# A change to a kernel

A Trainium2 kernel in raw Bass. Each change is traced through the code before it is run; then its result is given, and at the end why.

## The inputs

From the reference program:

~~~python
kernel_name = 'mk_decoder_postln_d1_seqx_r4_3ec612'
~~~

The reference program's inputs, by name, type and shape:

~~~text
x: float32 [8, 256, 256]
ctx_1024: float32 [8, 256, 256]
L0_attn_w_qkv: float32 [256, 768]
L0_attn_b_qkv: float32 [768]
L0_attn_w_proj: float32 [256, 256]
L0_attn_b_proj: float32 [256]
L0_xattn_Wq: float32 [256, 256]
L0_xattn_Wk: float32 [256, 256]
L0_xattn_Wv: float32 [256, 256]
L0_xattn_gru_wih: float32 [768, 256]
L0_xattn_gru_whh: float32 [768, 256]
L0_xattn_gru_bih: float32 [768]
L0_xattn_gru_bhh: float32 [768]
L0_xattn_slot_norm_w: float32 [256]
L0_xattn_input_norm_w: float32 [256]
L0_ffn_expert_sel: float32 [16, 256]
L0_ffn_keys: float32 [16, 256, 64]
L0_ffn_values: float32 [16, 64, 256]
L0_ffn_route_scale: float32 [1]
~~~

## The kernel

This version passes the check below. Parts that the changes do not touch are left out, as marked.

~~~python
from contextlib import ExitStack
import concourse.bass as bass
from concourse import mybir
F32, F32R, BF16 = mybir.dt.float32, mybir.dt.float32r, mybir.dt.bfloat16
ALU = mybir.AluOpType
ACT = mybir.ActivationFunctionType
AX = mybir.AxisListType
B, T, D = 8, 256, 256
P = 128
H, DH = 16, 16
NT = T // P
NC = D // P
G3 = 3 * D
NE, EH, TOPK = 16, 64, 4
NH = NE * EH // P
ITERS = 3
PAIRS = B // 2
LN_EPS, RMS_EPS = 1e-5, 1e-6
MASKED = -1e30
HI, LO = 0, 1
# ... lines 21 to 24 left out
LEAD = 4
TAIL = 8
K_ROWS = 2 * 3 * DH
# ... lines 28 to 34 left out
def after(engine, signal, count):
    if count > 0:
        engine.wait_ge(signal, count)
def decoder_layer(nc, x, xT, ctx, w_qkv, w_proj, wq, wk, wv, wihT, whhT, eselT, keys, values, cols, lines, out):
    stack = ExitStack()
    with stack:
        def sb(name, shape, dt=F32, where=stack):
            return where.enter_context(nc.sbuf_tensor(name, shape, dt))
        def sem(name):
            return stack.enter_context(nc.semaphore(name))
        events = []
        passed = sem("passed")
        def event(name, per, step=1):
            events.append((sem(name), per * step))
            return events[-1][0]
        ident = sb("ident", [P, P])
# ... lines 51 to 56 left out
        qk_w_hl = sb("qk_w_hl", [P, 2, NC, D], F32R)
        v_w_hl = sb("v_w_hl", [P, 2, NC, G3], F32R)
        whhT_hl = sb("whhT_hl", [P, 2, NC, G3], F32R)
        eselT_hl = sb("eselT_hl", [P, 2, NC, NE], F32R)
        cols_sb = sb("cols_sb", [P, 21])
        lines_sb = sb("lines_sb", [P, 2, D])
        bq_col, bih_col, bhh_col = cols_sb[:, 0:4], cols_sb[:, 4:10], cols_sb[:, 10:16]
        slot_col, input_col, route_col = cols_sb[:, 16:18], cols_sb[:, 18:20], cols_sb[:, 20:21]
        bv_row, bp_row = lines_sb[:, 0, :], lines_sb[:, 1, :]
        brz_col = sb("brz_col", [P, 4])
        x1T = sb("x1T", [P, NC, B * T])
        s1 = ExitStack()
        sa = ExitStack()
        wqkv_hl = sb("wqkv_hl", [P, 2, 3, NC, D], F32R, where=sa)
        xT_in = sb("xT_in", [P, NC, 2 * T], where=sa)
        xT_hl = sb("xT_hl", [P, 2, NC, 2 * T], F32R, where=sa)
        q_hl = sb("q_hl", [P, 2, 2, NC, T], F32R, where=sa)
        k_hl = sb("k_hl", [P, 2, 2, NC, T], F32R, where=sa)
# ... lines 75 to 91 left out
        q_op = sb("q_op", [K_ROWS + 1, 2, 2, H // 2, T], F32R, where=sq_op)
# ... lines 93 to 106 left out
        k_op = sb("k_op", [K_ROWS + 1, 2, H // 2, T], F32R, where=s1)
# ... lines 108 to 117 left out
        st_wq = sb("st_wq", [P, NC, D], where=s0)
        st_wk = sb("st_wk", [P, NC, D], where=s0)
        st_wv = sb("st_wv", [P, NC, D], where=s0)
        st_ihT = sb("st_ihT", [P, NC, G3], where=s0)
        st_hhT = sb("st_hhT", [P, NC, G3], where=s0)
        st_esel = sb("st_esel", [P, NC, NE], where=s0)
# ... lines 124 to 153 left out
        gate = sb("gate", [P, NT, NE])
        gsum = sb("gsum", [P, NT])
# ... lines 156 to 161 stand in the diff
        s_inv = sb("s_inv", [P, 2, NT], where=s2)
        tot = sb("tot", [P, T], where=s2)
# ... lines 164 to 170 left out
        bank = [stack.enter_context(nc.psum_tensor(f"bank{n}", [P, 512], F32)) for n in range(8)]
        def halves(b):
            return bank[b][:, :].rearrange("p (a n) -> p a n", a=2)
        w_in = [sem(f"w_in{n}") for n in range(9)]
        consts = sem("consts")
        prep_mm = sem("prep_mm")
        prep_act = sem("prep_act")
        prep_pool = sem("prep_pool")
        prep_dve = sem("prep_dve")
        ffn_in, ffn_hi, ffn_lo = sem("ffn_in"), sem("ffn_hi"), sem("ffn_lo")
        x_arr = [sem(f"x_arr{j}") for j in range(2)]
        xT_arr, xT_hi, xT_lo = sem("xT_arr"), sem("xT_hi"), sem("xT_lo")
        xr_ok = sem("xr_ok")
# ... lines 184 to 189 stand in the diff
        neg_mm, neg_ok = sem("neg_mm"), sem("neg_ok")
        neg_in = [sem(f"neg_in{h}") for h in range(2)]
        t_mm, exp_ok, sel_ok, pv_mm = sem("t_mm"), sem("exp_ok"), sem("sel_ok"), sem("pv_mm")
        a_ok, yT_mm, inv_ok, yn_ok = sem("a_ok"), sem("yT_mm"), sem("inv_ok"), sem("yn_ok")
        y_mm, y_hi, y_lo = sem("y_mm"), sem("y_hi"), sem("y_lo")
        pr_mm, u1_ok = sem("pr_mm"), sem("u1_ok")
        ln1, var1, rstd1, x1_ok = sem("ln1"), sem("var1"), sem("rstd1"), sem("x1_ok")
        x1T_mm, x1T_ok = sem("x1T_mm"), sem("x1T_ok")
# ... lines 198 to 223 left out
        cross_chain, expert_chain = sem("cross_chain"), sem("expert_chain")
# ... lines 225 to 228 left out
        BESIDE = {(0, 0): [("neg", 4, 1), ("k", 2, 2)], (0, 1): [("k", 2, 3)], (1, 1): [("yT", 2, -1)],
                  (2, 0): [("neg", 4, 2), ("v", 2, 2)], (2, 1): [("y", 2, -1)],
                  (3, 0): [("x1T", 2, -2)], (3, 1): [("pr", 2, -1)],
# ... lines 232 to 238 stand in the diff
            work = []
            for name, per, first in BESIDE.get((place, third), ()):
                low, high = BOUNDS[name]
                if low <= per * period + first < high:
# ... lines 243 to 246 left out
        for quad in QUADS_AND_TAIL:
            for third in range(3):
                for name, n in beside(quad, third):
                    turn += turn % 2 == 0 and (name, n) == ("x1T", B - 1)
                    for part in range(2 if name == "yT" else 1):
                        b = 6 + turn % 2
                        BESIDE_BANK[name, n, part], BESIDE_FREE[name, n, part] = b, freed[b]
                        freed[b] = {"neg": (neg_ok, n + 1), "k": (k_lo, n + 1), "q": (q_lo, n + 1), "v": (v_ok, n + 1),
# ... lines 255 to 260 stand in the diff
            return jobs + [(("vg", 3 * j + g), vg[g], vg_lo, 6, 6 + 3 * j + g + 1) for g in range(3)]
        def front(u):
# ... lines 263 to 301 left out
        def bank_free(jobs, i, key, final=False):
            at = [job[0] for job in jobs].index(key)
# ... lines 304 to 308 left out
        def split3(pe, dst, left, right, first, last):
            for n, (a, b) in enumerate(PASSES):
                mm = pe.matmul(dst, left(a), right(b), start=first and n == 0, stop=last and n == 2,
                               skip_group_check=True)
            return mm
# ... lines 314 to 319 left out
        def f32(ap):
            return ap.bitcast(F32)
        block = stack.enter_context(nc.Block())
        @block.sync
        def _(sp):
            def rows(w, n):
                return w.rearrange("(c p) n -> p c n", p=P)
# ... lines 327 to 329 left out
            def load_xT(pair):
                after(sp, xT_lo, 2 * pair)
                sp.dma_start(xT_in[:, :, :], rows(xT[pair, :, :], NC)).then_inc(xT_arr, 16)
            def rows_of(mem, n):
                return mem[n, :, :, :].rearrange("s (a d) w -> s d a w", a=3)
            def write_q(pair, b):
                sp.wait_ge(q_lo, 2 * pair + 2)
                dst = rows_of(q_rows, 2 * pair + b)
                hi = f32(q_hl[:, HI, b, :, :]).rearrange("p c t -> p (c t)")
                for part in range(2):
                    sp.dma_start(dst[:, :, part, :], hi).then_inc(rows_out[b], 16)
                sp.dma_start(dst[:, :, 2, :], f32(q_hl[:, LO, b, :, :]).rearrange("p c t -> p (c t)")).then_inc(rows_out[b], 16)
            def write_k(pair, b):
                sp.wait_ge(k_lo, 2 * pair + 2)
                dst = rows_of(k_rows, 2 * pair + b)
                hi = f32(k_hl[:, HI, b, :, :]).rearrange("p c t -> p (c t)")
                for part in range(0, 3, 2):
# ... lines 347 to 353 stand in the diff
                    sp.dma_start(f32(q_op[48 * e:48 * e + 48, n % 2, e, pairs, :]).rearrange("p q t -> p (q t)"),
                                 q_rows[n, :, :, :].rearrange("(s e) r w -> e r s w", e=2)[e, :, 2 * half:2 * half + 2, :]
                                 ).then_inc(ops_in[n % 2][half], 16)
                sp.dma_start(f32(k_op[0:K_ROWS, n % 2, pairs, :]).rearrange("p q t -> p (q t)"),
                             k_rows[n, :, :, :].rearrange("(s e) r w -> (e r) s w", e=2)[:, 2 * half:2 * half + 2, :]
                             ).then_inc(ops_in[n % 2][half], 16)
            def maxima(hh):
                n, half = hh // 2, hh % 2
                sp.wait_ge(neg_ok, hh + 1)
                for e in range(2):
                    sp.dma_start(f32(q_op[K_ROWS:K_ROWS + 1, n % 2, e, 4 * half:4 * half + 4, :]),
# ... lines 365 to 372 stand in the diff
            sp.dma_start(lines_sb[:, :, :], lines.rearrange("p (a n) -> p a n", a=2)).then_inc(w_in[4], 16)
            sp.dma_start(st_wv[:, :, :], rows(wv, NC)).then_inc(w_in[6], 16)
            sp.dma_start(st_ihT[:, :, :], rows(wihT, NC)).then_inc(w_in[6], 16)
# ... lines 376 to 388 stand in the diff
            for quad in QUADS_AND_TAIL:
                period, place = divmod(quad, 8)
                if 0 <= quad < QUADS - 8:
                    for signal, count in events[quad::QUADS - 8]:
                        sp.sem_inc(signal, count)
                if quad == QUADS - 10:
# ... lines 395 to 401 stand in the diff
                    if 2 <= 2 * period < B:
                        load_x(2 * period)
                elif place == 1 and 1 <= period + 1 < PAIRS:
                    write_k(period + 1, 0)
# ... lines 406 to 408 left out
                elif place == 3 and 1 <= period + 1 < PAIRS:
                    write_k(period + 1, 1)
                elif place == 4:
                    if 2 <= 2 * period + 2 < B:
                        operands(2 * period + 2, 1)
# ... lines 414 to 421 stand in the diff
                if quad % 2 == 0 and 0 <= quad // 2 + 1 < 2 * B:
                    maxima(quad // 2 + 1)
# ... lines 424 to 431 left out
            sp.dma_start(st_keys[:, :, :], rows(keys, NC)).then_inc(ffn_in, 16)
            sp.dma_start(st_values[:, :, :], rows(values, NH)).then_inc(ffn_in, 16)
# ... lines 434 to 440 left out
            for j in range(2):
                sp.wait_ge(stored[j], 16 * (PAIRS + 1))
        @block.gpsimd
        def _(pool):
            pool.memset(mean_col[:, :], 1.0 / D).then_inc(consts, 1)
            pool.memset(ident[:, :], 0.0).then_inc(consts, 1)
            pool.memset(mask32[:, :], 0.0).then_inc(consts, 1)
            pool.wait_ge(consts, 3)
            pool.affine_select(out=ident[:, :], in_=ident[:, :], compare_op=ALU.not_equal, fill=1.0,
                               base=0, pattern=[[-1, P]], channel_multiplier=1).then_inc(consts, 1)
            pool.affine_select(out=mask32[:, :], in_=mask32[:, :], compare_op=ALU.is_ge, fill=MASKED,
                               base=0, pattern=[[-1, P]], channel_multiplier=1).then_inc(consts, 1)
            pool.wait_ge(consts, 5)
            pool.tensor_copy(ident16[:, :], ident[:, :]).then_inc(consts, 1)
# ... lines 455 to 471 stand in the diff
            def text_lo(piece):
                pool.wait_ge(xT_hi, piece + 1)
                pool.tensor_tensor(xT_hl[:, LO, piece % 2, :], xT_in[:, piece % 2, :], f32(xT_hl[:, HI, piece % 2, :]),
                                   ALU.subtract).then_inc(xT_lo, 1)
# ... lines 476 to 480 left out
            def causal(tile, quad, third):
                pool.wait_ge(exp_ok, 3 * quad + third + 1)
# ... lines 483 to 491 left out
            def next_slots_lo(i, j):
                pool.wait_ge(sl_hi, due(UNITS, i, UNITS + j + 1))
                pool.tensor_tensor(slots_hl[:, j, LO, :, :], x1T[:, :, bass.ds((i + 1) * (2 * T) + j * T, T)],
                                   f32(slots_hl[:, j, HI, :, :]), ALU.subtract).then_inc(sl_lo, 1)
# ... lines 496 to 499 left out
            def first_context(quad):
# ... lines 501 to 505 left out
                    next_slots_lo(-1, 1)
                elif quad == QUADS + 2:
# ... lines 508 to 514 stand in the diff
                period, place = divmod(quad, 8)
                if place == 5 and 1 <= period + 2 < PAIRS:
                    text_lo(2 * (period + 2))
# ... lines 518 to 531 left out
                first_context(quad)
            pool.wait_ge(x1T_ok, B)
# ... lines 534 to 545 stand in the diff
                    j = u % 2
                    pool.wait_ge(at_hi, due(UNITS, i, u + 1))
                    pool.tensor_tensor(attn_hl[:, j, LO, :, :], attn[:, j, :, :],
                                                    f32(attn_hl[:, j, HI, :, :]), ALU.subtract).then_inc(at_lo, 1)
                for u in range(UNITS):
# ... lines 551 to 560 left out
                    if last and u < 4:
                        part, staged = ((keys_hl, st_keys), (values_hl, st_values))[u // 2]
                        half = slice(u % 2 * (NC if u < 2 else NH) // 2, (u % 2 + 1) * (NC if u < 2 else NH) // 2)
# ... lines 564 to 575 left out
            def experts(i, first=False):
                for j in range(2):
                    for g in range(4):
                        n = 4 * j + g
                        pool.wait_ge(h_hi, due(8, i, n + 1))
                        pool.tensor_tensor(hid_hl[:, j, LO, 2 * g:2 * g + 2, :], hid[:, g, :, :],
                                           f32(hid_hl[:, j, HI, 2 * g:2 * g + 2, :]), ALU.subtract).then_inc(h_lo, 1)
# ... lines 583 to 590 left out
        def _(act):
            def copy(dst, src, **kw):
                return act.activation(dst, src, ACT.Copy, **kw)
            act.wait_ge(consts, 1)
# ... lines 595 to 613 stand in the diff
                copy(negT[:, hh % 2, :], bank[BESIDE_BANK["neg", hh, 0]][0:8, 0:T]).then_inc(neg_ok, 1)
            def exps(quad, third):
                act.wait_ge(t_mm, 3 * quad + third + 1)
                after(act, pv_mm, quad - 2)
# ... lines 618 to 620 left out
            def heads_out(n, half):
                act.wait_ge(pv_mm, 4 * n + 2 * half + 2)
                after(act, yT_mm, 2 * n)
                copy(a_sb[:, half, :], bank[4 + half][:, :]).then_inc(a_ok, 1)
# ... lines 625 to 668 left out
            def scale(i, u):
                act.wait_ge(rb_mm, due(UNITS, i, u + 1))
                copy(rs_bc[:, u % 2, :], bank[1][:, 0:T]).then_inc(rb_ok, 1)
# ... lines 672 to 678 left out
            def attn_hi(i, u):
                j = u % 2
                act.wait_ge(at_ok, due(UNITS, i, u + 1))
                copy(attn_hl[:, j, HI, :, :], attn[:, j, :, :]).then_inc(at_hi, 1)
# ... lines 683 to 689 stand in the diff
                elif quad == QUADS - 4:
                    context_text_hi(-1, 0, True)
                    copy(slots_hl[:, 0, HI, :, :], next_text(-1, 0)).then_inc(sl_hi, 1)
# ... lines 693 to 699 left out
                elif quad == QUADS:
                    context_values_hi(-1, 0, 2, True)
                    context_text_hi(-1, 1, True)
                    copy(slots_hl[:, 1, HI, :, :], next_text(-1, 1)).then_inc(sl_hi, 1)
# ... lines 704 to 711 left out
                elif quad == QUADS + 4:
                    scale(-1, UNITS)
                    soft(-1, UNITS)
                elif quad == QUADS + 7:
# ... lines 716 to 746 stand in the diff
                    act.wait_ge(prep_pool, 1)
                for third in range(3):
                    key = place, third
                    if place % 2 == 0 and third == 1 and 0 <= quad // 2 + 1 < 2 * B:
# ... lines 751 to 787 left out
            def cross(i, last=False):
# ... lines 789 to 812 left out
                for u in range(UNITS):
# ... lines 814 to 826 left out
                        context_squares(i, 1)
                    if last and u < 4:
# ... lines 829 to 835 stand in the diff
                    if u + 1 < UNITS:
                        attn_hi(i, u + 1)
# ... lines 838 to 916 left out
        def _(dve):
            def sub_hi(dst, src, hi):
                return dve.tensor_tensor(dst, src, f32(hi), ALU.subtract)
            prep = [0]
            def step(ins):
                ins.then_inc(prep_dve, 1)
                prep[0] += 1
                dve.wait_ge(prep_dve, prep[0])
# ... lines 925 to 930 stand in the diff
                                         ALU.add, ALU.subtract).then_inc(lo, 1)
            def queries_lo(n, b):
                operand_lo(n, q_hl, bq_col[:, n % 2:n % 2 + 1], q_hi, q_lo, b)
            def keys_lo(n, b):
                operand_lo(n, k_hl, bq_col[:, NC + n % 2:NC + n % 2 + 1], k_hi, k_lo, b)
            def values_out(n, b):
                dve.wait_ge(v_mm, n + 1)
                after(dve, pv_mm, 4 * (n - 2))
                for t in range(NT):
                    r = dve.tensor_tensor(v_aug[:, n % 3, t, :, 0:DH], halves(b)[:, t, :].rearrange("p (h d) -> p h d", d=DH),
                                          bv_row[:, :].rearrange("p (h d) -> p h d", d=DH), ALU.add)
                r.then_inc(v_ok, 1)
            def maxima(quad, third):
                hh, s2 = quad // 2, quad % 2
                fill = 3 * quad + third
# ... lines 946 to 974 left out
                dve.tensor_tensor(u1[:, n % 2, :, :], halves(BESIDE_BANK["pr", n, 0]), x_in[:, n % 2, :, :], ALU.add).then_inc(u1_ok, 1)
# ... lines 976 to 999 left out
            def context_keys_lo(r, j, first=False):
                dve.wait_ge(kT_hi, due(2, r, 2 + j + 1))
                src = halves(context_bank(("kT", j), first))
                for c in range(NC):
                    ins = dve.scalar_tensor_tensor(kT_hl[:, j, LO, c, :], src[:, c, :], slot_col[:, c:c + 1],
                                                   f32(kT_hl[:, j, HI, c, :]), ALU.mult, ALU.subtract)
                ins.then_inc(kT_lo, 1)
            def context_values_lo(r, j, g, first=False):
                dve.wait_ge(vg_hi, due(6, r, 6 + 3 * j + g + 1))
                src = halves(context_bank(("vg", 3 * j + g), first))
                for row, size, t in VG_ROWS[g]:
                    rows = slice(2 * g + row, 2 * g + row + size)
                    ins = dve.scalar_tensor_tensor(vg_hl[:, j, LO, rows, :], src[:, row:row + size, :], c_rs[:, j, t:t + 1],
# ... lines 1013 to 1052 left out
            def first_context(quad):
# ... lines 1054 to 1077 left out
                    soft(-1, UNITS)
                elif quad == QUADS + 5:
                    soft_sum(-1, UNITS)
# ... lines 1081 to 1125 stand in the diff
                        keys_lo(2 * period + 2, BESIDE_BANK["k", 2 * period + 2, 0])
                    elif key == (0, 2) and 2 <= 2 * period + 3 < B:
                        keys_lo(2 * period + 3, BESIDE_BANK["k", 2 * period + 3, 0])
                    elif key == (1, 0) and 0 <= 2 * period - 2 < B:
# ... lines 1130 to 1135 left out
                    elif key == (2, 1) and 1 <= 2 * period + 2 < B:
                        values_out(2 * period + 2, BESIDE_BANK["v", 2 * period + 2, 0])
                    elif key == (2, 2) and 0 <= 2 * period - 1 < B:
                        heads_lo(2 * period - 1)
                    elif key == (3, 2) and 0 <= 2 * period - 1 < B:
# ... lines 1141 to 1147 stand in the diff
                    elif key == (5, 2) and 0 <= 2 * period < B:
                        inverse_sums(2 * period)
                        heads(2 * period, 0)
                    elif key == (6, 0) and 0 <= 2 * period < B:
# ... lines 1152 to 1354 left out
        def _(pe):
            def project(b, n, pair, which):
                for c in range(NC):
                    mm = split3(pe, bank[b][:, :], lambda a: wqkv_hl[:, a, which, c, n * P:(n + 1) * P],
                                lambda a: xT_hl[:, a, c, :], c == 0, c == 1)
                return mm
            def values_of(b, n):
                j = n % 2
                for t in range(NT):
                    at = j * T + t * P
                    for c in range(NC):
                        mm = split3(pe, halves(b)[:, t, :], lambda a: xT_hl[:, a, c, at:at + P],
                                    lambda a: wqkv_hl[:, a, 2, c, :], c == 0, c == 1)
                mm.then_inc(v_mm, 1)
# ... lines 1369 to 1376 stand in the diff
                        for e in range(2):
                            pe.matmul(bank[b][:, (2 * c + e) * P:(2 * c + e + 1) * P], q_op[0:K_ROWS, n % 2, e, pair_of(quad, c), 0:P],
                                      k_op[0:K_ROWS, n % 2, pair_of(quad, c), 0:P], start=c + e == 0, stop=False, skip_group_check=True)
                    mm = pe.matmul(bank[b][:, :].rearrange("p (h n) -> p h n", h=4), ident16[:, :], mask16[:, :, :],
# ... lines 1381 to 1388 left out
            def turned(quad, third):
                n, fill = quad // 4, 3 * quad + third
# ... lines 1391 to 1533 left out
            def first_context(quad):
# ... lines 1535 to 1558 left out
                elif quad == QUADS + 4:
                    scales(-1, UNITS, True)
# ... lines 1561 to 1596 stand in the diff
                        heads(quad - 1)
                    for name, n in beside(quad, third):
# ... lines 1599 to 1624 left out
            def cross(i, last=False):
# ... lines 1626 to 1650 left out
                for u in range(UNITS):
# ... lines 1652 to 1658 left out
                        context_text(i, 0)
                    if u + 1 < UNITS:
# ... lines 1661 to 1667 stand in the diff
                            transpose4(pe, FIRST_TEXT[j], lambda t, c: x2[:, j * NT + t, c * P:(c + 1) * P]).then_inc(tT_mm, 1)
                    if u == 4 and not last:
# ... lines 1670 to 1778 left out
~~~

## The check

Each version is built for the chip and then run in the instruction-level simulator with its race detector on. The run must end, and the outputs must be finite and agree with the reference within bounds. A version can fail by a data race, a semaphore race, a deadlock, NaN or inf, wrong values, a read of memory that it has not written, or a refusal by the build. The simulator fills memory that was never written with NaN and refuses most reads of bytes that still belong to an earlier tile.

## Change 1, to the kernel above

~~~diff
--- before.py
+++ after.py
@@ -156,6 +156,10 @@
         ginv = sb("ginv", [P, NT])
         gateT_hl = sb("gateT_hl", [P, 2, T], F32R)
         spread = sb("spread", [P, NH, P], F32R)
+        sp0 = ExitStack()
+        spot = sb("spot", [P, 6, K_ROWS], F32R, where=sp0)
+        spot_col = sb("spot_col", [P, 2, DH], where=sp0)
+        sp0.close()
         s2 = ExitStack()
         s_max = sb("s_max", [P, 2, NT], where=s2)
         s_sum = sb("s_sum", [P, 2, NT], where=s2)
@@ -184,6 +188,9 @@
         q_mm, q_hi, q_lo = sem("q_mm"), sem("q_hi"), sem("q_lo")
         k_mm, k_hi, k_lo = sem("k_mm"), sem("k_hi"), sem("k_lo")
         v_mm, v_ok = sem("v_mm"), sem("v_ok")
+        xT_first = [sem(f"xT_first{b}") for b in range(2)]
+        spot_in, spot_ok = sem("spot_in"), sem("spot_ok")
+        set_mm, set_q, set_k = sem("set_mm"), sem("set_q"), sem("set_k")
         rows_out = [sem(f"rows_out{b}") for b in range(2)]
         ops_in = [[sem(f"ops_in{b}{h}") for h in range(2)] for b in range(2)]
         n_mm, max_ok = sem("n_mm"), sem("max_ok")
@@ -232,7 +239,7 @@
                   (4, 0): [("neg", 4, 3), ("v", 2, 3)], (5, 1): [("yT", 2, 0)],
                   (6, 0): [("neg", 4, 4), ("q", 2, 4)], (6, 1): [("y", 2, 0)],
                   (7, 0): [("x1T", 2, -1), ("q", 2, 5)], (7, 1): [("pr", 2, 0)]}
-        BOUNDS = {"neg": (0, 16), "k": (2, 8), "q": (2, 8), "v": (1, 8), "yT": (0, 8), "y": (0, 8), "pr": (0, 8), "x1T": (0, 8)}
+        BOUNDS = {"neg": (0, 16), "k": (2, 8), "q": (2, 8), "v": (2, 8), "yT": (0, 8), "y": (0, 8), "pr": (0, 8), "x1T": (0, 8)}
         QUADS_AND_TAIL = range(-LEAD, QUADS + TAIL)
         def beside(quad, third):
             period, place = divmod(quad, 8)
@@ -255,6 +262,8 @@
                                     "yT": (yn_ok, 2 * n + part + 1), "y": (y_lo, n + 1), "pr": (u1_ok, n + 1),
                                     "x1T": (x1T_ok, n + 1)}[name]
                         turn += 1
+        def set_bank(n, use):
+            return 2 + (3 * n + use) % 4
         def context(j):
             cT, kT, *vg = ((0, 1, 3, 2, 0), (1, 0, 3, 6, 7))[j]
             jobs = [(("cT", j), cT, cT_lo, 2, 2 + j + 1), (("kT", j), kT, kT_lo, 2, 2 + j + 1)]
@@ -347,7 +356,7 @@
                     sp.dma_start(dst[:, :, part, :], hi).then_inc(rows_out[b], 16)
                 sp.dma_start(dst[:, :, 1, :], f32(k_hl[:, LO, b, :, :]).rearrange("p c t -> p (c t)")).then_inc(rows_out[b], 16)
             def operands(n, half):
-                sp.wait_ge(rows_out[n % 2], 16 * 6 * (n // 2 + 1))
+                sp.wait_ge(rows_out[n % 2], 16 * 6 * (n // 2))
                 after(sp, t_mm, 3 * (4 * (n - 2) + 2 * half + 2))
                 pairs = slice(4 * half, 4 * half + 4)
                 for e in range(2):
@@ -365,8 +374,9 @@
                                  f32(negT[4 * e:4 * e + 4, hh % 2, :])).then_inc(neg_in[hh % 2], 16)
             sp.dma_start(cols_sb[:, :], cols).then_inc(w_in[0], 16)
             sp.dma_start(st_qkv[:, 0, :, :], rows(w_qkv[0, :, :], NC)).then_inc(w_in[1], 16)
-            load_xT(0)
+            sp.dma_start(xT_in[:, :, 0:T], rows(xT[0, :, :], NC)[:, :, 0:T]).then_inc(xT_first[0], 16)
             sp.dma_start(st_qkv[:, 1, :, :], rows(w_qkv[1, :, :], NC)).then_inc(w_in[2], 16)
+            sp.dma_start(xT_in[:, :, T:], rows(xT[0, :, :], NC)[:, :, T:]).then_inc(xT_first[1], 16)
             sp.dma_start(st_qkv[:, 2, :, :], rows(w_qkv[2, :, :], NC)).then_inc(w_in[3], 16)
             sp.dma_start(st_wk[:, :, :], rows(wk, NC)).then_inc(w_in[5], 16)
             sp.dma_start(st_wq[:, :, :], rows(wq, NC)).then_inc(w_in[5], 16)
@@ -376,13 +386,6 @@
             sp.dma_start(st_hhT[:, :, :], rows(whhT, NC)).then_inc(w_in[7], 16)
             sp.dma_start(st_proj[:, :, :], rows(w_proj, NC)).then_inc(w_in[8], 16)
             sp.dma_start(st_esel[:, :, :], rows(eselT, NC)).then_inc(w_in[8], 16)
-            write_q(0, 0)
-            write_k(0, 0)
-            sp.wait_ge(consts, 15)
-            operands(0, 0)
-            operands(0, 1)
-            write_q(0, 1)
-            write_k(0, 1)
             load_xT(1)
             load_x(0)
             load_x(1)
@@ -395,7 +398,7 @@
                     for j in range(2):
                         sp.dma_start(c_in[:, j, :, :], ctx[j, :, :].rearrange("(t p) d -> p t d", p=P)).then_inc(c_arr[j], 16)
                 if place == 0:
-                    if 1 <= 2 * period + 1 < B:
+                    if 3 <= 2 * period + 1 < B:
                         operands(2 * period + 1, 1)
                     if 1 <= period + 1 < PAIRS:
                         write_q(period + 1, 0)
@@ -414,8 +417,7 @@
                     if 2 <= 2 * period + 1 < B:
                         load_x(2 * period + 1)
                 elif place == 6:
-                    if 1 <= 2 * period + 3 < B:
-                        after(sp, consts, 17 if period == -1 else 0)
+                    if 3 <= 2 * period + 3 < B:
                         operands(2 * period + 3, 0)
                     if 2 <= period + 3 < PAIRS:
                         load_xT(period + 3)
@@ -455,17 +457,26 @@
             for e in range(4):
                 pool.tensor_copy(mask16[:, e, :], mask32[:, :]).then_inc(consts, 1)
             pool.memset(half_neg[:, :], -0.5).then_inc(consts, 1)
+            pool.memset(f32(spot[:, :, :]), 0.0).then_inc(consts, 1)
+            pool.wait_ge(consts, 12)
+            pool.wait_ge(spot_in, 1)
+            def rows_of_part(kind, e, part):
+                at = 3 * DH * e + DH * part
+                pool.tensor_copy(spot[:, kind, at:at + DH], spot_col[:, e, :]).then_inc(spot_ok, 1)
             for e in range(2):
-                pool.memset(f32(q_op[:, 0, e, :, :]), 0.0).then_inc(consts, 1)
-            pool.wait_ge(consts, 13)
+                for part in range(2):
+                    rows_of_part(e, e, part)
+                rows_of_part(2 + e, e, 2)
+                for part in range(0, 3, 2):
+                    rows_of_part(4, e, part)
+                rows_of_part(5, e, 1)
+            pool.wait_ge(spot_ok, 12)
             for batch in range(2):
                 pool.memset(f32(k_op[K_ROWS:K_ROWS + 1, batch, :, :]), 1.0).then_inc(consts, 1)
-            pool.wait_ge(consts, 15)
-            for e in range(2):
-                pool.memset(f32(q_op[:, 1, e, :, :]), 0.0).then_inc(consts, 1)
+            pool.wait_ge(consts, 14)
             for batch in range(3):
                 pool.memset(v_aug[:, batch, :, :, :], 1.0).then_inc(consts, 1)
-            pool.wait_ge(consts, 20)
+            pool.wait_ge(consts, 17)
             def rstd(i, var, ev, std, k, slot):
                 pool.wait_ge(var, due(2, i, k))
                 pool.tensor_tensor(std[:, 1, :], std[:, 0, :], half_neg[:, :], ALU.pow).then_inc(ev, 1)
@@ -508,7 +519,7 @@
                     slot_norm(-1, UNITS)
                 elif quad == QUADS + 4:
                     slot_norm(-1, UNITS + 1)
-            pool.wait_ge(prep_act, 7)
+            pool.wait_ge(prep_act, 5)
             pool.tensor_tensor(wproj_hl[:, LO, :, :], st_proj[:, :, :], f32(wproj_hl[:, HI, :, :]), ALU.subtract).then_inc(prep_pool, 1)
             pool.wait_ge(w_in[4], 16)
             for quad in QUADS_AND_TAIL:
@@ -534,12 +545,12 @@
             pool.memset(spread32[:, :, :], 0.0).then_inc(consts, 1)
             pool.memset(f32(gateT_hl[:, :, :]), 0.0).then_inc(consts, 1)
             pool.memset(prb[:, :, NE:], -1.0).then_inc(consts, 1)
-            pool.wait_ge(consts, 23)
+            pool.wait_ge(consts, 20)
             for n, off in enumerate((0, 32)):
                 rows = spread32[off:off + 32, :, :].rearrange("p c (e m) -> p (c e) m", e=2)
                 pool.affine_select(out=rows, in_=rows, compare_op=ALU.not_equal, fill=1.0, base=0,
                                    pattern=[[-1, NE], [0, EH]], channel_multiplier=1).then_inc(consts, 1)
-            pool.wait_ge(consts, 25)
+            pool.wait_ge(consts, 22)
             pool.tensor_copy(spread[:, :, :], spread32[:, :, :]).then_inc(consts, 1)
             def cross(i, last=False):
                 def attn_lo(u):
@@ -595,19 +606,34 @@
             copy(warm[:, :], mean_col[:, :])
             def text_hi(piece):
                 pair, c = divmod(piece, 2)
-                act.wait_ge(xT_arr, 16 * (pair + 1))
+                act.wait_ge(xT_arr, 16 * pair)
                 after(act, v_mm, 2 * pair)
                 copy(xT_hl[:, HI, c, :], xT_in[:, c, :]).then_inc(xT_hi, 1)
             def operand_hi(n, mm, hl, bias, hi, b):
                 pair, c = divmod(n, 2)
                 act.wait_ge(mm, n + 1)
+                if pair == 1:
+                    act.wait_ge(set_mm, 24)
                 for batch in range(2):
-                    after(act, rows_out[batch], 16 * 6 * pair)
+                    after(act, rows_out[batch], 16 * 6 * (pair - 1))
                 act.activation(hl[:, HI, :, c, :], halves(b), ACT.Identity, bias=bias).then_inc(hi, 1)
             def queries_hi(n, b):
                 operand_hi(n, q_mm, q_hl, bq_col[:, n % 2:n % 2 + 1], q_hi, b)
             def keys_hi(n, b):
                 operand_hi(n, k_mm, k_hl, bq_col[:, NC + n % 2:NC + n % 2 + 1], k_hi, b)
+            def first_text_hi(batch):
+                act.wait_ge(xT_first[batch], 16)
+                copy(xT_hl[:, HI, :, batch * T:(batch + 1) * T], xT_in[:, :, batch * T:(batch + 1) * T]).then_inc(xT_hi, 1)
+            def first_operand_hi(batch, mm, hl, bias, hi, b):
+                act.wait_ge(mm, batch + 1)
+                for c in range(NC):
+                    r = act.activation(hl[:, HI, batch, c, :], halves(b)[:, c, :], ACT.Identity, bias=bias[:, c:c + 1])
+                r.then_inc(hi, 1)
+            def set_queries(n):
+                batch, s = divmod(n, 4)
+                for e in range(2):
+                    act.wait_ge(set_mm, 3 * n + e + 1)
+                    copy(q_op[0:K_ROWS, batch, e, 2 * s:2 * s + 2, :], halves(set_bank(n, e))[0:K_ROWS, :, :]).then_inc(set_q, 1)
             def maxima_out(hh):
                 act.wait_ge(neg_mm, hh + 1)
                 after(act, neg_in[hh % 2], 32 * (hh // 2))
@@ -683,7 +709,7 @@
             def first_context(quad):
                 if quad == QUADS - 7:
                     for batch in range(2):
-                        act.wait_ge(rows_out[batch], 16 * 6 * PAIRS)
+                        act.wait_ge(rows_out[batch], 16 * 6 * (PAIRS - 1))
                     context_squares(-1, 0)
                 elif quad == QUADS - 6:
                     context_squares(-1, 1)
@@ -716,31 +742,39 @@
                     attn_hi(-1, UNITS)
             act.wait_ge(w_in[1], 16)
             copy(wqkv_hl[:, HI, 0, :, :], st_qkv[:, 0, :, :], scale=float(DH) ** -0.5).then_inc(prep_act, 1)
-            text_hi(0)
-            text_hi(1)
             for n in (1, 2):
+                first_text_hi(n - 1)
                 act.wait_ge(w_in[1 + n], 16)
                 copy(wqkv_hl[:, HI, n, :, :], st_qkv[:, n, :, :]).then_inc(prep_act, 1)
             act.wait_ge(prep_dve, 1)
-            for n in range(2):
-                queries_hi(n, 4 + n)
-            for n in range(2):
-                keys_hi(n, 6 + n)
-            for c in range(NC):
-                act.wait_ge(prep_mm, 1)
-                act.activation(qk_w_hl[:, HI, c, :], halves(3)[:, c, :], ACT.Identity, scale=input_col[:, c:c + 1]).then_inc(prep_act, 1)
+            first_operand_hi(0, q_mm, q_hl, bq_col[:, 0:NC], q_hi, 4)
+            first_operand_hi(0, k_mm, k_hl, bq_col[:, NC:2 * NC], k_hi, 6)
+            first_operand_hi(1, q_mm, q_hl, bq_col[:, 0:NC], q_hi, 5)
+            set_queries(0)
+            first_operand_hi(1, k_mm, k_hl, bq_col[:, NC:2 * NC], k_hi, 7)
+            for n in range(1, 4):
+                set_queries(n)
             act.wait_ge(w_in[7], 16)
             copy(whhT_hl[:, HI, :, :], st_hhT[:, :, :]).then_inc(prep_act, 1)
             act.wait_ge(w_in[8], 32)
             copy(wproj_hl[:, HI, :, :], st_proj[:, :, :]).then_inc(prep_act, 1)
             copy(eselT_hl[:, HI, :, :], st_esel[:, :, :]).then_inc(prep_act, 1)
-            for c in range(NC):
-                for half, blocks in enumerate((slice(0, 4 * P), slice(4 * P, G3))):
-                    act.wait_ge(prep_mm, 2 + 2 * c + half)
-                    act.activation(v_w_hl[:, HI, c, blocks], bank[4 + 2 * c + half][:, 0:blocks.stop - blocks.start],
-                                   ACT.Identity, scale=input_col[:, c:c + 1]).then_inc(prep_act, 1)
+            def context_weights_hi():
+                act.wait_ge(prep_mm, 1)
+                for c in range(NC):
+                    act.activation(qk_w_hl[:, HI, c, :], halves(6)[:, c, :], ACT.Identity, scale=input_col[:, c:c + 1]).then_inc(prep_act, 1)
+                for c in range(NC):
+                    for half, blocks in enumerate((slice(0, 4 * P), slice(4 * P, G3))):
+                        act.wait_ge(prep_mm, 2 + 2 * c + half)
+                        act.activation(v_w_hl[:, HI, c, blocks], bank[7 - half][:, 0:blocks.stop - blocks.start],
+                                       ACT.Identity, scale=input_col[:, c:c + 1]).then_inc(prep_act, 1)
             for quad in QUADS_AND_TAIL:
                 period, place = divmod(quad, 8)
+                if quad in (-4, -3):
+                    for n in range(2):
+                        set_queries(2 * quad + 12 + n)
+                if quad == -3:
+                    context_weights_hi()
                 if quad == 0:
                     act.wait_ge(prep_mm, 5)
                     act.wait_ge(prep_dve, 15)
@@ -829,7 +863,7 @@
                         part, staged = ((keys_hl, st_keys), (values_hl, st_values))[u // 2]
                         half = slice(u % 2 * (NC if u < 2 else NH) // 2, (u % 2 + 1) * (NC if u < 2 else NH) // 2)
                         act.wait_ge(ffn_in, 32)
-                        act.wait_ge(consts, 26)
+                        act.wait_ge(consts, 23)
                         copy(part[:, HI, half, :], staged[:, half, :]).then_inc(ffn_hi, 1)
                     if u == 4 and not last:
                         context_text_hi(i, 0)
@@ -925,6 +959,20 @@
             def text_lo(piece):
                 dve.wait_ge(xT_hi, piece + 1)
                 sub_hi(xT_hl[:, LO, piece % 2, :], xT_in[:, piece % 2, :], xT_hl[:, HI, piece % 2, :]).then_inc(xT_lo, 1)
+            def first_text_lo(batch):
+                dve.wait_ge(xT_hi, batch + 1)
+                at = slice(batch * T, (batch + 1) * T)
+                sub_hi(xT_hl[:, LO, :, at], xT_in[:, :, at], xT_hl[:, HI, :, at]).then_inc(xT_lo, 1)
+            def first_operand_lo(batch, hl, bias, hi, lo, b):
+                dve.wait_ge(hi, batch + 1)
+                for c in range(NC):
+                    r = dve.scalar_tensor_tensor(hl[:, LO, batch, c, :], halves(b)[:, c, :], bias[:, c:c + 1],
+                                                 f32(hl[:, HI, batch, c, :]), ALU.add, ALU.subtract)
+                r.then_inc(lo, 1)
+            def set_keys(n):
+                batch, s = divmod(n, 4)
+                dve.wait_ge(set_mm, 3 * n + 3)
+                dve.tensor_copy(k_op[0:K_ROWS, batch, 2 * s:2 * s + 2, :], halves(set_bank(n, 2))[0:K_ROWS, :, :]).then_inc(set_k, 1)
             def operand_lo(n, hl, bias, hi, lo, b):
                 dve.wait_ge(hi, n + 1)
                 dve.scalar_tensor_tensor(hl[:, LO, :, n % 2, :], halves(b), bias, f32(hl[:, HI, :, n % 2, :]),
@@ -1081,45 +1129,58 @@
                 elif quad == QUADS + 7:
                     totals(-1, UNITS)
                     weights(-1, UNITS)
+            dve.wait_ge(consts, 5)
+            dve.tensor_reduce(spot_col[:, :, :].rearrange("p e d -> p (e d)"), ident[:, :].rearrange("p (s m) -> p m s", s=4),
+                              AX.X, ALU.add).then_inc(spot_in, 1)
             dve.wait_ge(w_in[0], 16)
             step(dve.tensor_scalar(bq_col[:, 0:NC], bq_col[:, 0:NC], float(DH) ** -0.5, None, ALU.mult))
             dve.wait_ge(prep_act, 1)
             step(dve.scalar_tensor_tensor(wqkv_hl[:, LO, 0, :, :], st_qkv[:, 0, :, :], float(DH) ** -0.5,
                                           f32(wqkv_hl[:, HI, 0, :, :]), ALU.mult, ALU.subtract))
-            text_lo(0)
-            text_lo(1)
             for n in (1, 2):
+                first_text_lo(n - 1)
                 dve.wait_ge(prep_act, 1 + n)
                 step(sub_hi(wqkv_hl[:, LO, n, :, :], st_qkv[:, n, :, :], wqkv_hl[:, HI, n, :, :]))
-            for n in range(2):
-                queries_lo(n, 4 + n)
-            for n in range(2):
-                keys_lo(n, 6 + n)
+            first_operand_lo(0, q_hl, bq_col[:, 0:NC], q_hi, q_lo, 4)
+            first_operand_lo(0, k_hl, bq_col[:, NC:2 * NC], k_hi, k_lo, 6)
+            first_operand_lo(1, q_hl, bq_col[:, 0:NC], q_hi, q_lo, 5)
+            set_keys(0)
+            first_operand_lo(1, k_hl, bq_col[:, NC:2 * NC], k_hi, k_lo, 7)
+            set_keys(1)
             step(dve.tensor_tensor(brz_col[:, :], bih_col[:, 0:4], bhh_col[:, 0:4], ALU.add))
             step(dve.tensor_scalar(brz_col[:, :], brz_col[:, :], 0.5, None, ALU.mult))
             step(dve.tensor_scalar(slot_col[:, :], slot_col[:, :], float(D) ** -0.5, None, ALU.mult))
-            for c in range(NC):
-                dve.wait_ge(prep_act, 5)
-                step(dve.scalar_tensor_tensor(qk_w_hl[:, LO, c, :], halves(3)[:, c, :], input_col[:, c:c + 1],
-                                              f32(qk_w_hl[:, HI, c, :]), ALU.mult, ALU.subtract))
             dve.wait_ge(w_in[4], 16)
-            dve.wait_ge(consts, 20)
-            values_out(0, 2)
-            dve.wait_ge(prep_act, 6)
-            step(sub_hi(whhT_hl[:, LO, :, :], st_hhT[:, :, :], whhT_hl[:, HI, :, :]))
-            dve.wait_ge(prep_act, 8)
-            step(sub_hi(eselT_hl[:, LO, :, :], st_esel[:, :, :], eselT_hl[:, HI, :, :]))
-            for c in range(NC):
-                for half, blocks in enumerate((slice(0, 4 * P), slice(4 * P, G3))):
-                    dve.wait_ge(prep_act, 9 + 2 * c + half)
-                    step(dve.scalar_tensor_tensor(v_w_hl[:, LO, c, blocks], bank[4 + 2 * c + half][:, 0:blocks.stop - blocks.start],
-                                                  input_col[:, c:c + 1], f32(v_w_hl[:, HI, c, blocks]), ALU.mult, ALU.subtract))
+            dve.wait_ge(consts, 17)
+            set_keys(2)
+            values_out(0, 6)
+            set_keys(3)
+            values_out(1, 7)
+            def context_weights_lo():
+                for c in range(NC):
+                    dve.wait_ge(prep_act, 8)
+                    step(dve.scalar_tensor_tensor(qk_w_hl[:, LO, c, :], halves(6)[:, c, :], input_col[:, c:c + 1],
+                                                  f32(qk_w_hl[:, HI, c, :]), ALU.mult, ALU.subtract))
+                for c in range(NC):
+                    for half, blocks in enumerate((slice(0, 4 * P), slice(4 * P, G3))):
+                        dve.wait_ge(prep_act, 9 + 2 * c + half)
+                        step(dve.scalar_tensor_tensor(v_w_hl[:, LO, c, blocks], bank[7 - half][:, 0:blocks.stop - blocks.start],
+                                                      input_col[:, c:c + 1], f32(v_w_hl[:, HI, c, blocks]), ALU.mult, ALU.subtract))
             for quad in QUADS_AND_TAIL:
                 period, place = divmod(quad, 8)
                 for third in range(3):
                     key = place, third
                     if quad + LEAD < QUADS:
                         maxima(quad + LEAD, third)
+                    if quad in (-4, -3) and third < 2:
+                        set_keys(2 * quad + 12 + third)
+                    if (quad, third) == (-3, 2):
+                        context_weights_lo()
+                    if (quad, third) == (-1, 2):
+                        dve.wait_ge(prep_act, 4)
+                        step(sub_hi(whhT_hl[:, LO, :, :], st_hhT[:, :, :], whhT_hl[:, HI, :, :]))
+                        dve.wait_ge(prep_act, 6)
+                        step(sub_hi(eselT_hl[:, LO, :, :], st_esel[:, :, :], eselT_hl[:, HI, :, :]))
                     if key == (0, 0) and 0 <= 2 * period - 2 < B:
                         variance(2 * period - 2)
                     elif key == (0, 1) and 2 <= 2 * period + 2 < B:
@@ -1141,7 +1202,7 @@
                         residual(2 * period - 1)
                     elif key == (4, 0) and 0 <= 2 * period - 1 < B:
                         variance(2 * period - 1)
-                    elif key == (5, 0) and 1 <= 2 * period + 3 < B:
+                    elif key == (5, 0) and 2 <= 2 * period + 3 < B:
                         values_out(2 * period + 3, BESIDE_BANK["v", 2 * period + 3, 0])
                     elif key == (5, 1) and 0 <= 2 * period - 1 < B:
                         norm(2 * period - 1)
@@ -1369,8 +1430,11 @@
             def natural(quad, third):
                 n, fill = quad // 4, 3 * quad + third
                 b = fill % 2
-                if third == 0 and quad % 2 == 0:
-                    pe.wait_ge(ops_in[n % 2][quad // 2 % 2], 16 * 3 * (n // 2 + 1))
+                if third == 0 and n < 2:
+                    pe.wait_ge(set_q, 2 * quad + 2)
+                    pe.wait_ge(set_k, quad + 1)
+                elif third == 0 and quad % 2 == 0:
+                    pe.wait_ge(ops_in[n % 2][quad // 2 % 2], 16 * 3 * (n // 2))
                 after(pe, max_ok, fill - 1)
                 if third == 0:
                     for c in range(2):
@@ -1561,36 +1625,80 @@
                     state(-1, UNITS, ("hn",), True)
                 elif quad == QUADS + 7:
                     totals(-1, UNITS, True)
+            def project_first(b, batch, which):
+                for m in range(NC):
+                    for c in range(NC):
+                        mm = split3(pe, halves(b)[:, m, :], lambda a: wqkv_hl[:, a, which, c, m * P:(m + 1) * P],
+                                    lambda a: xT_hl[:, a, c, batch * T:(batch + 1) * T], c == 0, c == 1)
+                mm.then_inc((q_mm, k_mm)[which], 1)
+            def set_rows(n):
+                batch, s = divmod(n, 4)
+                if n == 0:
+                    pe.wait_ge(spot_ok, 12)
+                if s == 0:
+                    pe.wait_ge(q_lo, batch + 1)
+                    pe.wait_ge(k_lo, batch + 1)
+                for use in range(3):
+                    fill = 3 * n + use
+                    b = set_bank(n, use)
+                    if fill < 4:
+                        pe.wait_ge(q_lo, 1 + fill // 3)
+                    elif (fill - 4) % 3 == 2:
+                        pe.wait_ge(set_k, (fill - 4) // 3 + 1)
+                    else:
+                        pe.wait_ge(set_q, 2 * ((fill - 4) // 3) + (fill - 4) % 3 + 1)
+                    rows = slice(32 * s, 32 * s + 32)
+                    hl, high, low = (q_hl, use, 2 + use) if use < 2 else (k_hl, 4, 5)
+                    pe.matmul(bank[b][0:K_ROWS, :], spot[rows, high, :], hl[rows, HI, batch, :, :], start=True, stop=False)
+                    pe.matmul(bank[b][0:K_ROWS, :], spot[rows, low, :], hl[rows, LO, batch, :, :], start=False, stop=True
+                              ).then_inc(set_mm, 1)
+            def context_weights():
+                pe.wait_ge(w_in[5], 32)
+                pe.wait_ge(v_ok, 1)
+                for c in range(NC):
+                    for o in range(NC):
+                        mm = pe.matmul(halves(6)[:, c, :], st_wk[:, o, c * P:(c + 1) * P], st_wq[:, o, :], start=o == 0, stop=o == 1)
+                mm.then_inc(prep_mm, 1)
+                pe.wait_ge(w_in[6], 32)
+                pe.wait_ge(v_ok, 2)
+                for c in range(NC):
+                    for half, (lo, size) in enumerate(((0, 512), (512, 256))):
+                        after(pe, prep_dve, (0, 9, 10, 11)[2 * c + half])
+                        for o in range(NC):
+                            mm = pe.matmul(bank[7 - half][:, 0:size], st_wv[:, o, c * P:(c + 1) * P], st_ihT[:, o, lo:lo + size],
+                                           start=o == 0, stop=o == 1)
+                        mm.then_inc(prep_mm, 1)
             pe.wait_ge(prep_dve, 2)
+            pe.wait_ge(xT_lo, 1)
+            project_first(4, 0, 0)
+            pe.wait_ge(prep_dve, 3)
+            project_first(6, 0, 1)
             pe.wait_ge(xT_lo, 2)
-            for n in range(2):
-                project(4 + n, n, 0, 0).then_inc(q_mm, 1)
-            pe.wait_ge(prep_dve, 3)
-            for n in range(2):
-                project(6 + n, n, 0, 1).then_inc(k_mm, 1)
+            project_first(5, 1, 0)
+            set_rows(0)
+            project_first(7, 1, 1)
+            set_rows(1)
             pe.wait_ge(prep_dve, 4)
-            values_of(2, 0)
-            pe.wait_ge(w_in[5], 32)
-            for c in range(NC):
-                for o in range(NC):
-                    mm = pe.matmul(halves(3)[:, c, :], st_wk[:, o, c * P:(c + 1) * P], st_wq[:, o, :], start=o == 0, stop=o == 1)
-            mm.then_inc(prep_mm, 1)
-            pe.wait_ge(w_in[6], 32)
-            for c in range(NC):
-                for half, (lo, size) in enumerate(((0, 512), (512, 256))):
-                    pe.wait_ge((q_lo, k_lo)[c], half + 1)
-                    for o in range(NC):
-                        mm = pe.matmul(bank[4 + 2 * c + half][:, 0:size], st_wv[:, o, c * P:(c + 1) * P], st_ihT[:, o, lo:lo + size],
-                                       start=o == 0, stop=o == 1)
-                    mm.then_inc(prep_mm, 1)
-            pe.wait_ge(consts, 20)
+            pe.wait_ge(k_lo, 1)
+            values_of(6, 0)
+            set_rows(2)
+            set_rows(3)
+            pe.wait_ge(k_lo, 2)
+            values_of(7, 1)
+            pe.wait_ge(consts, 17)
             for quad in QUADS_AND_TAIL:
                 for third in range(3):
                     if quad + LEAD < QUADS:
                         natural(quad + LEAD, third)
-                    if quad == -LEAD and third == 0:
-                        pe.wait_ge(prep_dve, 15)
-                        pe.wait_ge(v_ok, 1)
+                    if quad in (-4, -3) and third < 2:
+                        set_rows(2 * quad + 12 + third)
+                    if (quad, third) == (-3, 2):
+                        context_weights()
+                    if (quad, third) == (-2, 0):
+                        pe.wait_ge(prep_dve, 13)
+                    if (quad, third) == (0, 0):
+                        pe.wait_ge(set_q, 16)
+                        pe.wait_ge(set_k, 8)
                     if 0 <= quad < QUADS:
                         turned(quad, third)
                     if third == 2 and 0 <= quad - 1 < QUADS:
@@ -1661,7 +1769,7 @@
                         totals(i, u + 1)
                         state(i, u + 1)
                     if u == 4 and last:
-                        pe.wait_ge(consts, 26)
+                        pe.wait_ge(consts, 23)
                         pe.wait_ge(rb_ok, due(UNITS, i, UNITS))
                         pe.wait_ge(sc_ok, due(UNITS, i, UNITS))
                         for j in range(2):
~~~

### Trace

1. Hunks in diff order.
   - Allocation: `spot` [128,6,96] F32R and `spot_col` [128,2,16] on `sp0`, closed at once, so `s2` reuses the bytes.
   - Semaphores: `xT_first` x2, `spot_in`, `spot_ok`, `set_mm`, `set_q`, `set_k`.
   - `BOUNDS["v"]` starts at 2; `set_bank` cycles banks 2..5.
   - SP: `rows_out` threshold drops one pair; split first xT load; DRAM round trip of pair 0 removed; `operands` starts at 3 in two places.
   - Pool: q_op memsets replaced by building `spot`; `consts` thresholds shift; `prep_act` wait 5.
   - ACT: `first_text_hi`, `first_operand_hi`, `set_queries`, `context_weights_hi`; new q_hl/k_hl guards.
   - DVE: the spot_col reduction, `first_*_lo`, `set_keys`, late weight residuals.
   - PE: new `natural` waits, `project_first`, `set_rows`, late `context_weights` on banks 6 and 7.

2. Pool `consts`. Memsets 3, affine_selects 5, ident16 6, mask16 10, half_neg 11, spot memset 12, k_op ones 14, v_aug 17. Later 20, 22, 23. Every printed threshold agrees. DVE waits for 5, which needs both affine_selects. `spot_ok`: per e, 2+1+2+1 = 6, total 12, equal to both waits.

3. Is `spot` the right selector? The reduction views ident as (s=4, m=32) and sums over s, so spot_col[p,e,d]=1 iff p%32 = 16e+d. Query kind e fills row groups 0 and 1 of head e, kind 2+e group 2; keys use kind 4 for groups 0 and 2, kind 5 for group 1. That is hi,hi,lo against hi,lo,hi, as `write_q` and `write_k` lay out. Output columns are (c,t), written to pairs 2s and 2s+1. The DRAM path gives q = 2s + c, because w is (c t). Same layout. Selecting with 1.0 keeps each value alone in its row, so nothing is summed.

4. The q_op zero memset is gone. Who writes the other head's 48 rows? `copy(q_op[0:K_ROWS, batch, e, 2 * s:2 * s + 2, :]` writes all 96 rows; 2 batches, 2 e, 4 s cover everything, with zeros from `spot`. Later `operands` touches only `48 * e:48 * e + 48`, so the zeros stay. Row 96 comes from `maxima`'s DMA, four pairs per hh and both e. `natural` reads only 0:K_ROWS. k_op row 96 is set by memset, and PE waits `consts` 17. No unwritten read in the printed lines.

5. Bank rotation. Fills 0,1,2,3 go to banks 2,3,4,5. Bank 4 held q of batch 0: fill 2 waits q_lo 1. Bank 5: fill 3 waits q_lo 2. Fill 4 needs fill 0 read: set_q 1. Fill 6 needs fill 2: set_k 1. Fill 8 needs fill 4 (n=1, use 1): set_q 4. Fill 23 needs fill 19 (n=6, use 1): 15//3=5 with remainder 0 is the formula for fill 19 itself, so for 23 the value is 19//3=6, remainder 1, set_q 14; the copy of n=6, e=1 is the 14th. At (0,0) PE waits set_q 16 and set_k 8 before `turned`. Closed.

6. PE operand legality. Rows 32s..32s+32 on both operands, output partitions 0..95: row starts 0/32/64/96 are allowed. Two row tiles in one bank would collide only if concurrent; the waits of step 5 put a drained read between them. The output is [96,512] while the moving side is [32,2,256]; both stream 512 elements. The Trainium skill does not say whether the builder compares ranks.

7. Start-up order. PE: q0, k0, q1, set_rows(0), k1, set_rows(1), v0, set_rows(2), set_rows(3), v1. ACT: q0, k0, q1, set_queries(0), k1, set_queries 1..3. DVE: q0, k0, q1, set_keys(0), k1, set_keys(1), set_keys(2), values_out(0), set_keys(3), values_out(1). set_rows(0) wants q_lo 1 and k_lo 1, which need only q0 and k0. set_rows(2) wants set_k 1, set_q 3 and 4. set_rows(3) begins with set_k 2, which precedes DVE's `consts` wait. values_of(6,0) waits k_lo 1 and values_of(7,1) k_lo 2, so banks 6 and 7 are free. No cycle; up to `consts` 17 Pool depends only on `spot_in`, DVE's first instruction.

8. Loop quads -4 and -3. PE: natural(0,0), set_rows(4), natural(0,1), set_rows(5), natural(0,2); then 6 and 7. DVE interleaves maxima and set_keys alike; ACT runs set_queries(4) and (5). set_rows(4) fill 12 needs set_k 3, fill 13 set_q 7: already produced. natural(4,0) runs at quad 0 and wants set_q 10, set_k 5: available. The body of `pair_of` is left out.

9. `prep_act`: 1,2,3 qkv, 4 hh, 5 proj, 6 esel, 7-8 qk, 9-12 v. Waits 4, 5, 6, 8 and 9+2c+half fit. `prep_dve`: 4 after qkv, 7 after slot_col, 8-9 qk, 10-13 v, 14-15 hh and esel. PE's (0,9,10,11): bank 6 reused after 9, bank 7 after 10, bank 6 after 11. PE waits 13 at (-2,0), and the first beside jobs are neg 0 and q 2 exactly there, since v 1 is out of bounds now. ACT's prep_dve 15 at quad 0 is met by DVE at (-1,2), which needs nothing from ACT's quad 0.

10. Removing v 1 shifts beside turns by one. Before x1T 7 there are 16+6+6+6+16+8+8+7 = 73 turns, odd, so x1T 7 stays on bank 7 without the skip. Pr 7 changes from bank 7 to 6. The tail's fixed context banks meet these through lines left out; BESIDE_FREE follows the turn automatically.

11. Reuse of q_hl/k_hl. Pair 1 waits `set_mm` 24; all reads by set_rows are then done, and DVE's reads come before them via q_lo/k_lo. Pair 2 waits rows_out 96, final 288 = 96*3. `operands(2)` waits 96; `natural` for n=2 waits 48. xT_arr: pair 1 waits 16, the first `load_xT`. That load waits xT_lo 2, which follows both first halves' reads. Consistent.

12. Staging lifetime. st_hhT and st_esel are now read until (-1,2). ACT's first exps still wait prep_mm 5, prep_dve 15 and prep_pool 1 at quad 0. Could DVE's maxima scratch lie over staging? Its allocation is left out; no printed line shows an overlap.

13. `spot` address. `gateT_hl` is memset only after `x1T_ok` reaches B, so buffers here may share bytes with earlier phases. `spot` is written at start-up and read until set_mm 24. What lives at that address then depends on lines left out. `s2` tensors are used only after PE's set_rows. This cannot be closed from print, nor does any line show a clash.

14. Weighing. Counts, banks and rows close. The riskiest new access is `turned` reading q_op's formerly memset rows, closed by the full 96-row copy and `pe.wait_ge(set_q, 16)`. The residual risk is `spot` or late staging overlapping a live buffer, which would be a data race. The forecast is a pass.

Verdict before the run: it passes the check (chance of passing: 77 in 100).

### Result

The version passed the check.

## Why change 1 passed

A near version failed with a data race:

~~~text
RaceCondition: Serialization hazard (Pool instruction with Q7 core 6 writing SBUF partitions 96-111 then Pool instruction with Q7 core 0 writing SBUF partitions 96-111): the earlier instruction is Pool instruction #29 and engine Pool is only synchronized with Pool instructions through #17 when the current instruction issues; two Q7 cores both reading, or both writing, the same 16 SBUF partitions at the same time can corrupt data and hang the Pool engine (seen on trn2 hardware). Make the Pool engine wait for the earlier instruction's completion before it issues the current one.
Earlier instruction:
[cut]
~~~

From that version to this one (the hunks that bear on the fault; 5 others are left out):

~~~diff
--- before.py
+++ after.py
@@ -470,6 +471,8 @@
                     rows_of_part(4, e, part)
                 rows_of_part(5, e, 1)
+            pool.wait_ge(spot_ok, 12)
             for batch in range(2):
                 pool.memset(f32(k_op[K_ROWS:K_ROWS + 1, batch, :, :]), 1.0).then_inc(consts, 1)
+            pool.wait_ge(consts, 14)
             for batch in range(3):
                 pool.memset(v_aug[:, batch, :, :, :], 1.0).then_inc(consts, 1)
~~~

The fragile place is the Pool start-up block. The twelve `pool.tensor_copy(spot[:, kind, at:at + DH], ...)` start at partition 0, so core 6 writes partitions 96 to 111. The next memset writes `k_op[K_ROWS:K_ROWS + 1, ...]`, which starts at partition 96, so core 0 writes there. The Trainium skill's GPSIMD page says consecutive Pool instructions are no barrier between cores. The message gives the deciding rule: two cores may not write the same 16 partitions unless Pool waits for the earlier completion.

The near version went from the copies to that memset without a wait. Its message names core 6, then core 0, on 96-111, with Pool synchronized through #17 and the earlier instruction #29. The distance of twelve fits the twelve copies, so #29 is likely the last copy and the later one likely the first `k_op` memset; the listing is cut. The passing version has `pool.wait_ge(spot_ok, 12)` there, and the twelve increments make it full completion.

`pool.wait_ge(consts, 14)` guards the reverse: core 0 on `k_op` row 96, then core 6 in the full-height `v_aug` memset. That gap alone is not run. The earlier kernel had waits on `consts` 13 and 15 around the same `k_op` memsets.

On a chip. No chip run of this version is shown, and a pass in the simulator leaves that open.

The trace in hindsight. The forecast was right. Its reasons missed the core hazard. Step 2 recounted `spot_ok` to 12 and `consts` to 14 and 17, which shows the waits can be met, but did not ask why Pool waits on its own work. Step 14 named `turned` reading `q_op` as riskiest instead. Steps 8, 10, 12, 13 and 14 touch left-out lines: `pair_of`, the tail's fixed context banks, the maxima scratch, the addresses around `spot`, the body of `turned`. The pass settles, for the simulator, the doubts of steps 12 and 13 about overlap, and the rank question of step 6 for the build.

To carry over. When a change adds or reorders Pool compute instructions, compare the start partitions of neighbours: where one starts at 0 and reaches past partition 96 and the next starts at 96, a different core serves the same 16 partitions, and if both write them or both read them Pool must wait for the earlier one's completion.
